# A change to a kernel

A Trainium2 kernel in raw Bass. Each change is traced through the code before it is run; then its result is given, and at the end why.

## The inputs

From the reference program:

~~~python
kernel_name = 'mk_vit_tower_d1_tok_img1024_r4_64fd41'
~~~

The reference program's inputs, by name, type and shape:

~~~text
x: float32 [4, 5, 128, 128]
L0_tok_W: float32 [320, 256]
L0_tok_gamma: float32 [256]
L0_attn_ln_w: float32 [256]
L0_attn_ln_b: float32 [256]
L0_attn_W_qkv: float32 [256, 768]
L0_attn_b_qkv: float32 [768]
L0_attn_W_proj: float32 [256, 256]
L0_attn_b_proj: float32 [256]
L0_ffn_router_w: float32 [256, 8]
L0_ffn_w_in: float32 [8, 256, 256]
L0_ffn_b_in: float32 [8, 256]
L0_ffn_w_out: float32 [8, 256, 256]
L0_ffn_b_out: float32 [8, 256]
~~~

## The kernel

This version passes the check below. Parts that the changes do not touch are left out, as marked.

~~~python
from contextlib import ExitStack
import concourse.bass as bass
from concourse import mybir
F32 = mybir.dt.float32
F32R = mybir.dt.float32r
BF16 = mybir.dt.bfloat16
U32 = mybir.dt.uint32
ALU = mybir.AluOpType
ACT = mybir.ActivationFunctionType
AX = mybir.AxisListType.X
P = 128
B, N, D, H, DH, E = 4, 256, 256, 16, 16, 8
NT = N // P
NC = D // P
KF = 107
NF = 3
EPS = 1e-5
SCALE = DH ** -0.5
Q_PIECE = [0, 0, 1, 1, 0, 2]
K_PIECE = [0, 1, 0, 1, 2, 0]
SLOTS = len(Q_PIECE)
MROW = SLOTS * DH
KSC = MROW + 3
BY_SWDGE = ((1, 0), (1, 2), (1, 5))
G = 4
def build(nc, xT, w_tok, w_attn, w_in, w_out, columns, row_params, b_out, out):
    with ExitStack() as ctx:
        def sb(name, shape, dt=F32):
            return ctx.enter_context(nc.sbuf_tensor(name, shape, dt))
        def sem(name):
            return ctx.enter_context(nc.semaphore(name))
        bank = [ctx.enter_context(nc.psum_tensor(f"bank{i}", [P, 512], F32)) for i in range(8)]
        ps_s, ps_t, ps_l1 = bank[0:2], bank[2:4], bank[4:6]
        ps_l2, ps_x = bank[6], bank[7]
        cols = sb("cols", [P, P + E + 2 * NC + 4 + E * NC])
        at = [0]
        def columns_of(n):
            at[0] += n
            return cols[:, at[0] - n:at[0]]
        ident, iota, lnw, lnb, bqk = (columns_of(n) for n in (P, E, NC, NC, 4))
        bin_ = columns_of(E * NC).rearrange("p (e c) -> p e c", c=NC)
# ... lines 42 to 54 left out
        OV, OP, OR = 4 * P, 4 * P + D, 4 * P + 2 * D
# ... lines 56 to 66 left out
        def part(a):
            used[0] += a * D
            return stage_o[:, used[0] - a * D:used[0]].rearrange("p (a n) -> p a n", a=a)
        oT, weighted = part(G), part(NT)
        acc, g = [part(NT), part(NT)], [part(NC), part(NC)]
# ... lines 72 to 118 left out
        s_lgmax, s_gate, s_gateT, s_accini, s_acc = sem("s_lgmax"), sem("s_gate"), sem("s_gateT"), sem("s_accini"), sem("s_acc")
        s_znhi, s_znlo, s_glo_last = sem("s_znhi"), sem("s_znlo"), sem("s_glo_last")
        s_tok, s_znTp, s_qkp, s_vp = sem("s_tok"), sem("s_znTp"), sem("s_qkp"), sem("s_vp")
        s_S, s_mT, s_ST, s_pv = sem("s_S"), sem("s_mT"), sem("s_ST"), sem("s_pv")
        s_oTp, s_onTp, s_proj, s_x2Tp = sem("s_oTp"), sem("s_onTp"), sem("s_proj"), sem("s_x2Tp")
        s_lgTp, s_lgp, s_gTp, s_bo = sem("s_lgTp"), sem("s_lgp"), sem("s_gTp"), sem("s_bo")
        s_l1, s_l2 = sem("s_l1"), sem("s_l2")
        s_wahi, s_wihi, s_wohi = sem("s_wahi"), sem("s_wihi"), sem("s_wohi")
        s_znT, s_p0, s_qkf, s_exp = sem("s_znT"), sem("s_p0"), sem("s_qkf"), sem("s_exp")
        s_oT, s_othi, s_x2hi, s_lgT, s_ex = sem("s_oT"), sem("s_othi"), sem("s_x2hi"), sem("s_lgT"), sem("s_ex")
        s_mrow, s_identb, s_warm = sem("s_mrow"), sem("s_identb"), sem("s_warm")
        s_gelu, s_ghi, s_weighted = sem("s_gelu"), sem("s_ghi"), sem("s_weighted")
        pool_own, s_ones, s_nhalf, s_rstd = sem("pool_own"), sem("s_ones"), sem("s_nhalf"), sem("s_rstd")
        s_wilo, s_wolo, s_glo = sem("s_wilo"), sem("s_wolo"), sem("s_glo")
        s_rem, s_p1, s_p2 = ([sem(f"s_{n}{i}") for i in range(2)] for n in ("rem", "p1_", "p2_"))
        def stacked(images):
            return 16 * (2 * SLOTS * images - len(BY_SWDGE))
        out_v = out.rearrange("b (t p) d -> b p t d", p=P)
        def half(bk, i):
            return bk[:, i * N:(i + 1) * N]
        def both(bk):
            return bk[:, :].rearrange("p (t n) -> p t n", n=N)
        def two(i):
            return slice(2 * i, 2 * i + 2)
        def ps_tok(b):
            return ps_l2 if b == 1 else ps_x
        def ps_qk(b, i):
            return {(0, 1): ps_l1[0], (1, 0): ps_l2}.get((b, i), ps_x)
        def ps_v(b):
            return {0: ps_l1[1], 1: ps_l2}.get(b, ps_x)
        def ps_pv(b, i):
            return (ps_s if b else ps_l1)[i]
        def ps_expert(b, e):
            return ps_x if b == B - 1 and e % 2 else ps_l2
        ps_last = [ps_x, ps_s[0]]
        def slot(st, s):
            return st[s * DH:(s + 1) * DH, :, :].rearrange("d (h m) n -> d h (m n)", m=2)
        block = ctx.enter_context(nc.Block())
        @block.sync
        def _(sp):
            def load_x(b):
                if b >= 1:
                    sp.wait_ge(s_xlo, b)
                sp.dma_start(x_raw[:], xT[:, :, b * N:(b + 1) * N]).then_inc(d_x, 16)
            def stack(b):
                if b >= 1:
                    sp.wait_ge(s_ST, H * b)
                for i, (st, table) in enumerate(((q_st, Q_PIECE), (k_st, K_PIECE))):
                    for pc in range(3):
                        if pc == 0:
                            sp.wait_ge(s_p0, 2 * b + i + 1)
                        else:
                            sp.wait_ge((s_p1, s_p2)[pc - 1][i], b + 1)
                        for s in range(SLOTS):
                            if table[s] == pc and not (b == 0 and (i, s) in BY_SWDGE):
                                sp.dma_start(slot(st, s), piece[pc][:, two(i), :]).then_inc(d_stack, 16)
            def max_rows(b, hh):
                sp.wait_ge(s_mrow, 2 * b + hh + 1)
                sp.dma_start(q_st[MROW:KSC, hh * 8:hh * 8 + 8, :], m_row[:]).then_inc(d_m[hh], 16)
            sp.dma_start(wt_raw, w_tok).then_inc(d_wt, 16)
            load_x(0)
            sp.dma_start(stage_a[:], w_attn).then_inc(d_wa, 16)
            sp.dma_start(stage_i[:], w_in).then_inc(d_wi, 16)
            load_x(1)
            sp.wait_ge(s_wt, 1)
            sp.dma_start(wo_raw, w_out).then_inc(d_wo, 16)
# ... lines 185 to 202 left out
        def _(pool):
            n_own = [0]
            def link(ins):
                n_own[0] += 1
                ins.then_inc(pool_own, 1)
                pool.wait_ge(pool_own, n_own[0])
            def rsqrt(k):
                pool.wait_ge(s_mv, k + 1)
                link(pool.tensor_scalar(var_eps[:], mv[:, :, 1], EPS, None, ALU.add))
                pool.tensor_tensor(rstd[:], var_eps[:], nhalf[:], ALU.pow).then_inc(s_rstd, 1)
            def g_low(b, e):
                k = E * b + e
                pool.wait_ge(s_gelu, k + 1)
                pool.wait_ge(s_ghi, k + 1)
                if k >= 2:
                    pool.wait_ge(s_l2, k - 1)
                pool.tensor_tensor(g_lo[e % 2][:], g[e % 2][:], g_hi[e % 2][:].bitcast(F32), ALU.subtract).then_inc(s_glo, 1)
            def add_weighted(b, e):
                n_weighted[0] += 1
                pool.wait_ge(s_weighted, n_weighted[0])
                if e == 0:
                    pool.wait_ge(s_accini, b + 1)
                else:
                    pool.wait_ge(s_acc, E * b + e)
                pool.tensor_tensor(acc[b % 2][:], weighted[:], acc[b % 2][:], ALU.add).then_inc(s_acc, 1)
            def wi_low(experts, last=False):
                ins = pool.tensor_tensor(wi_lo[:, experts], wi_raw[:, experts], wi_hi[:, experts].bitcast(F32), ALU.subtract)
                if last:
                    ins.then_inc(s_wilo, 1)
            def wo_low():
                pool.tensor_tensor(wo_lo[:], wo_raw, wo_hi[:].bitcast(F32), ALU.subtract).then_inc(s_wolo, 1)
            n_weighted = [0]
            pool.memset(nhalf[:], -0.5).then_inc(s_nhalf, 1)
            pool.wait_ge(s_nhalf, 1)
            pool.memset(v_aug[:, :, :, DH:2 * DH], 1.0).then_inc(s_ones, 1)
            pool.wait_ge(s_ones, 1)
            pool.memset(k_st[MROW:KSC, :, :], 1.0).then_inc(s_ones, 1)
            pool.wait_ge(s_ones, 2)
            for i in range(3):
                rsqrt(ln_index(0, i))
            pool.wait_ge(s_wihi, 1)
            wi_low(slice(0, 4))
            rsqrt(ln_index(1, 0))
            for i, s in BY_SWDGE:
                pc = (Q_PIECE, K_PIECE)[i][s]
                if pc == 0:
                    pool.wait_ge(s_p0, i + 1)
                else:
                    pool.wait_ge((s_p1, s_p2)[pc - 1][i], 1)
                pool.dma_start(slot((q_st, k_st)[i], s), piece[pc][:, two(i), :]).then_inc(d_stack_pool, 16)
            rsqrt(ln_index(1, 1))
            rsqrt(ln_index(1, 2))
            wi_low(slice(4, E), last=True)
            pool.wait_ge(s_wohi, 1)
            wo_low()
            for t in range(B + 1):
                now, front, moe = t < B, 1 <= t < B - 1, t >= 1
                if moe:
                    g_low(t - 1, 0)
                if t >= 2:
                    add_weighted(t - 2, 7)
                if moe:
                    g_low(t - 1, 1)
                    add_weighted(t - 1, 0)
                    g_low(t - 1, 2)
                    add_weighted(t - 1, 1)
                    g_low(t - 1, 3)
                if front:
                    for i in range(3):
                        rsqrt(ln_index(t + 1, i))
                if moe:
                    g_low(t - 1, 4)
                    g_low(t - 1, 5)
                if now:
                    rsqrt(ln_index(t, 3))
                if moe:
                    g_low(t - 1, 6)
                if moe and now:
                    g_low(t - 1, 7)
        @block.scalar
        def _(act):
            act.dma_start(cols[:], columns).then_inc(d_cols, 16)
            act.dma_start(rowp[:], row_params.partition_broadcast(P)).then_inc(d_rowp, 16)
            act.dma_start(bo[:], b_out).then_inc(d_bo, 16)
            def znT_out(b):
                act.wait_ge(s_znTp, b + 1)
                if b == 0:
                    act.wait_ge(d_cols, 16)
                if b >= 1:
                    act.wait_ge(s_znlo, b)
                    act.wait_ge(s_znhi, b)
                act.activation(znT[:, 0, :], half(ps_tok(b), 0), ACT.Identity, bias=lnb[:, 0:1], scale=lnw[:, 0:1])
                act.activation(znT[:, 1, :], half(ps_tok(b), 1), ACT.Identity, bias=lnb[:, 1:2],
                               scale=lnw[:, 1:2]).then_inc(s_znT, 1)
            def qk_out(b, i):
                act.wait_ge(s_qkp, 2 * b + i + 1)
                if b >= 1:
                    act.wait_ge(d_stack, stacked(b))
                    act.wait_ge(s_rem[i], b)
                for m in range(2):
                    last = act.activation(piece[0][:, 2 * i + m, :], half(ps_qk(b, i), m), ACT.Identity,
                                          bias=bqk[:, 2 * i + m:2 * i + m + 1])
                last.then_inc(s_p0, 1)
                for m in range(2):
                    last = act.activation(qk[:, 2 * i + m, :], half(ps_qk(b, i), m), ACT.Identity,
                                          bias=bqk[:, 2 * i + m:2 * i + m + 1])
                last.then_inc(s_qkf, 1)
            n_warm = [0]
            def load_table(func):
                if n_warm[0]:
                    act.wait_ge(s_warm, n_warm[0])
                else:
                    act.wait_ge(s_nhalf, 1)
                n_warm[0] += 1
                act.activation(warm[:], nhalf[:, 0:1], func).then_inc(s_warm, 1)
            def max_rows_out(b, hh):
                k = 2 * b + hh
                act.wait_ge(s_mT, k + 1)
                if k >= 1:
                    act.wait_ge(d_m[(k - 1) % 2], 16 * ((k - 1) // 2 + 1))
                act.activation(m_row[:], ps_x[0:3 * H // 2, 0:N], ACT.Copy).then_inc(s_mrow, 1)
            def exp(b, h):
                act.wait_ge(s_ST, H * b + h + 1)
                if b == 0 and h == 0:
                    act.wait_ge(s_wilo, 1)
                if H * b + h >= 2 * G:
                    act.wait_ge(s_pv, (H * b + h - 2 * G) // G + 1)
                act.activation(probs[:, h % (2 * G), :, :], both(ps_t[h % 2]), ACT.Exp, scale=SCALE).then_inc(s_exp, 1)
            def o_out(b):
                act.wait_ge(s_pv, G * (b + 1))
                if b == 0:
                    act.wait_ge(s_wolo, 1)
                if b >= 1:
                    act.wait_ge(s_onTp, b)
                for i in range(2):
                    last = act.activation(oT[:, 2 * i:2 * i + 2, :], both(ps_pv(b, i)), ACT.Copy)
                last.then_inc(s_oT, 1)
            def oT_high(b):
                act.wait_ge(s_onTp, b + 1)
                if b >= 1:
                    act.wait_ge(s_proj, b)
                act.activation(oT_hi[:], both(ps_s[0]), ACT.Copy).then_inc(s_othi, 1)
            def x2T_high(b):
                act.wait_ge(s_x2Tp, b + 1)
                if b >= 2:
                    act.wait_ge(s_l1, E * (b - 1))
                act.activation(x2T_hi[b % 2][:], both(ps_t[0]), ACT.Copy).then_inc(s_x2hi, 1)
            def logits(b):
                act.wait_ge(s_lgTp, b + 1)
                if b >= 1:
                    act.wait_ge(s_lgp, b)
                act.activation(lgT, ps_t[1][0:E, 0:N], ACT.Copy).then_inc(s_lgT, 1)
            def logits_exp(b):
                act.wait_ge(s_lgmax, b + 1)
                for tt in range(NT):
                    last = act.activation(ex[:, tt, :], ps_t[0][:, tt * E:(tt + 1) * E], ACT.Exp, bias=lg_max[:, tt:tt + 1])
                last.then_inc(s_ex, 1)
            def gelu(b, e):
                k = E * b + e
                act.wait_ge(s_l1, k + 1)
                if k >= 2:
                    act.wait_ge(s_glo, k - 1)
                for hc in range(NC):
                    last = act.activation(g[e % 2][:, hc, :], half(ps_l1[e % 2], hc), ACT.Gelu_apprx_tanh,
                                          bias=bin_[:, e, hc:hc + 1])
                last.then_inc(s_gelu, 1)
                act.wait_ge(s_gelu, k + 1)
                if k >= 2:
                    act.wait_ge(s_l2, k - 1)
                act.activation(g_hi[e % 2][:], g[e % 2][:], ACT.Copy).then_inc(s_ghi, 1)
            def weigh(b, e):
                act.wait_ge(s_l2, E * b + e + 1)
                if e == 0:
                    act.wait_ge(s_gate, b + 1)
                if b > 0 or e > 0:
                    act.wait_ge(s_acc, E * b + e)
                for tt in range(NT):
                    last = act.activation(weighted[:, tt, :], half(ps_expert(b, e), tt), ACT.Copy,
                                          scale=gate[b % 2][:, tt, e:e + 1])
                last.then_inc(s_weighted, 1)
            act.wait_ge(d_wa, 16)
            act.activation(wa_hi[:, :, 0:OR + E], wa_raw, ACT.Copy).then_inc(s_wahi, 1)
            act.wait_ge(d_wi, 16)
            act.activation(wi_hi[:], wi_raw, ACT.Copy).then_inc(s_wihi, 1)
            act.wait_ge(d_cols, 16)
            act.activation(ident_b[:], ident, ACT.Copy).then_inc(s_identb, 1)
            znT_out(0)
            act.wait_ge(d_wo, 16)
            act.activation(wo_hi[:], wo_raw, ACT.Copy).then_inc(s_wohi, 1)
            qk_out(0, 0)
            qk_out(0, 1)
            for t in range(B + 1):
                now, front, moe = t < B, 1 <= t < B - 1, t >= 1
                if t == 0:
                    znT_out(1)
                if moe:
                    gelu(t - 1, 0)
                if t >= 2:
                    weigh(t - 2, 7)
                if moe:
                    gelu(t - 1, 1)
                    weigh(t - 1, 0)
                if now:
                    max_rows_out(t, 0)
                if moe:
                    gelu(t - 1, 2)
                    weigh(t - 1, 1)
                    gelu(t - 1, 3)
                if moe and now:
                    load_table(ACT.Exp)
                if now:
                    for h in range(H):
                        exp(t, h)
                        if h == (1 if t else 3):
                            max_rows_out(t, 1)
                if moe and now:
                    load_table(ACT.Gelu_apprx_tanh)
                if now:
                    o_out(t)
                if moe:
                    gelu(t - 1, 4)
                if front:
                    znT_out(t + 1)
                if now:
                    oT_high(t)
                if moe:
                    gelu(t - 1, 5)
                if front:
                    qk_out(t + 1, 0)
                if moe:
                    gelu(t - 1, 6)
                if front:
                    qk_out(t + 1, 1)
                if now:
                    x2T_high(t)
                if moe:
                    gelu(t - 1, 7)
                if moe and now:
                    load_table(ACT.Exp)
                if now:
                    logits(t)
                    logits_exp(t)
                    load_table(ACT.Gelu_apprx_tanh)
        @block.vector
        def _(dve):
            n_own = [0]
            def link(ins):
                n_own[0] += 1
                ins.then_inc(dve_own, 1)
                dve.wait_ge(dve_own, n_own[0])
            def moments(src, k, meanwhile=None):
                for tt in range(NT):
                    ins = dve.bn_stats(stats[:, tt, :], src[:, tt, :])
                link(ins)
                if k >= 1:
                    dve.wait_ge(s_rstd, k)
                for tt in range(NT):
                    ins = dve.bn_aggr(mv[:, tt, :], stats[:, tt, :])
                ins.then_inc(s_mv, 1)
                if meanwhile:
                    meanwhile()
                dve.wait_ge(s_rstd, k + 1)
            def normed(dst, src):
                for tt in range(NT):
                    ins = dve.tensor_scalar(dst[:, tt, :], src[:, tt, :], mv[:, tt, 0:1], rstd[:, tt:tt + 1],
                                            ALU.subtract, ALU.mult)
                return ins
            def split_x(b):
                dve.wait_ge(d_x, 16 * (b + 1))
                if b >= 1:
                    dve.wait_ge(s_tok, b)
                link(dve.tensor_copy(x_hi[:], x_raw[:]))
                dve.tensor_tensor(x_lo[:], x_raw[:], x_hi[:].bitcast(F32), ALU.subtract).then_inc(s_xlo, 1)
            def wa_low(cols_, chunk):
                dve.wait_ge(s_wahi, 1)
                dve.tensor_tensor(wa_lo[:, chunk, cols_], wa_raw[:, chunk, cols_], wa_hi[:, chunk, cols_].bitcast(F32),
                                  ALU.subtract).then_inc(s_wa, 1)
            def first_norm(b, meanwhile=None):
                dve.wait_ge(s_tok, b + 1)
                tok = both(ps_tok(b))
                moments(tok, ln_index(b, 0), meanwhile)
                link(normed(z, tok))
                if b == 0:
                    dve.wait_ge(d_rowp, 16)
                for tt in range(NT):
                    ins = dve.tensor_tensor(h0[:, tt, :], z[:, tt, :], gam, ALU.mult)
                link(ins)
            def later_norms(b, meanwhile=(None, None)):
                moments(h0, ln_index(b, 1), meanwhile[0])
                link(normed(z, h0))
                moments(z, ln_index(b, 2), meanwhile[1])
                if b >= 1:
                    dve.wait_ge(s_znTp, b)
                if b >= 2:
                    dve.wait_ge(s_x2Tp, b - 1)
                normed(zn, z).then_inc(s_zn, 1)
            def residual(b):
                dve.wait_ge(s_zn, b + 1)
                link(dve.tensor_tensor(z[:], z[:], h0[:], ALU.add))
                for tt in range(NT):
                    ins = dve.tensor_tensor(resid[b % 2][:, tt, :], z[:, tt, :], bp, ALU.add)
                ins.then_inc(s_resid, 1)
                dve.wait_ge(s_resid, b + 1)
            def zn_split(b):
                dve.wait_ge(s_znT, b + 1)
                if b >= 1:
                    dve.wait_ge(s_vp, b)
                dve.tensor_copy(znT_hi[:], znT[:]).then_inc(s_znhi, 1)
                dve.wait_ge(s_znhi, b + 1)
                dve.tensor_tensor(znT_lo[:], znT[:], znT_hi[:].bitcast(F32), ALU.subtract).then_inc(s_znlo, 1)
# ... lines 513 to 526 left out
            def second_qk_out(i):
                dve.wait_ge(s_qkp, 2 + i + 1)
                dve.wait_ge(d_stack, stacked(1))
                for dst, done in ((piece[0], s_p0), (qk, s_qkf)):
                    for m in range(2):
                        ins = dve.tensor_scalar(dst[:, 2 * i + m, :], half(ps_qk(1, i), m),
                                                bqk[:, 2 * i + m:2 * i + m + 1], None, ALU.add)
                    ins.then_inc(done, 1)
            def v_out(b):
                dve.wait_ge(s_vp, b + 1)
                if b == 0:
                    dve.wait_ge(s_ones, 2)
                    dve.wait_ge(d_rowp, 16)
                if b >= 1:
                    dve.wait_ge(s_pv, G * b)
                for tt in range(NT):
                    ins = dve.tensor_tensor(v_aug[:, tt, :, 0:DH],
                                            half(ps_v(b), tt).rearrange("p (h d) -> p h d", d=DH),
                                            bv.rearrange("p (h d) -> p h d", d=DH), ALU.add)
                ins.then_inc(s_vaug, 1)
            def head_max(b, h):
                dve.wait_ge(s_S, H * b + h + 1)
                dve.tensor_reduce(neg_max[:, :, h], both(ps_s[h % 2]), AX, ALU.max, negate=True).then_inc(s_max, 1)
            def max_piece(b, hh, i):
                k = 2 * b + hh
                whole, pc = neg_max[:, :, 8 * hh:8 * hh + 8], m_piece[hh]
                if i == 0:
                    dve.wait_ge(s_max, H * b + 8 * hh + 8)
                    if b >= 1:
                        dve.wait_ge(s_mT, k - 1)
                    ins = dve.tensor_copy(pc[:, :, 0, :], whole)
                else:
                    dve.wait_ge(s_mp, 4 * k + i)
                if i == 1:
                    ins = dve.tensor_tensor(m_rem[:], whole, pc[:, :, 0, :], ALU.subtract)
                if i == 2:
                    ins = dve.tensor_copy(pc[:, :, 1, :], m_rem[:])
                if i == 3:
                    ins = dve.tensor_tensor(pc[:, :, 2, :], m_rem[:], pc[:, :, 1, :], ALU.subtract)
                ins.then_inc(s_mp, 1)
            def add_expert(b, e):
                k = E * b + e
                dve.wait_ge(s_l2, k + 1)
                a = acc[b % 2]
                if e == 0:
                    dve.wait_ge(s_accini, b + 1)
                else:
                    dve.wait_ge(s_acc, k)
                for tt in range(NT):
                    ins = dve.scalar_tensor_tensor(out=a[:, tt, :], in0=half(ps_expert(b, e), tt), scalar=gate[b % 2][:, tt, e:e + 1],
                                                   in1=a[:, tt, :], op0=ALU.mult, op1=ALU.add)
                ins.then_inc(s_acc, 1)
            def last_g_low():
                dve.wait_ge(s_ghi, E * B)
                dve.wait_ge(s_l2, E * B - 2)
                dve.tensor_tensor(g_lo[1][:], g[1][:], g_hi[1][:].bitcast(F32), ALU.subtract).then_inc(s_glo_last, 1)
            def last_add():
                dve.wait_ge(s_acc, E * B - 1)
                a = acc[(B - 1) % 2]
                for tt in range(NT):
                    dve.wait_ge(s_l2, E * B + tt)
                    dve.scalar_tensor_tensor(out=a[:, tt, :], in0=half(ps_last[tt], 0),
                                             scalar=gate[(B - 1) % 2][:, tt, E - 1:E], in1=a[:, tt, :],
                                             op0=ALU.mult, op1=ALU.add).then_inc(s_acc, 1)
            def normalise(b):
                dve.wait_ge(s_oTp, b + 1)
                heads = [ps_t[tt][:, :].rearrange("p (h d) -> p h d", d=2 * DH) for tt in range(NT)]
                for tt in range(NT):
                    ins = dve.reciprocal(o_rs[:, tt, :], heads[tt][:, :, DH])
                link(ins)
                for tt in range(NT):
                    ins = dve.tensor_tensor(o_n[:, tt, :].rearrange("p (h d) -> p h d", d=DH), heads[tt][:, :, 0:DH],
                                            o_rs[:, tt, :].unsqueeze(2).to_broadcast([P, H, DH]), ALU.mult)
                ins.then_inc(s_on, 1)
            def oT_low(b):
                dve.wait_ge(s_othi, b + 1)
                dve.tensor_tensor(oT_lo[:], both(ps_s[0]), oT_hi[:].bitcast(F32), ALU.subtract).then_inc(s_otlo, 1)
            def attn_out(b, meanwhile):
                h1 = acc[b % 2]
                dve.wait_ge(s_proj, b + 1)
                if b >= 2:
                    dve.wait_ge(d_out, 16 * (b - 1))
                dve.tensor_tensor(h1[:], both(ps_s[1]), resid[b % 2][:], ALU.add).then_inc(s_h1, 1)
                dve.wait_ge(s_h1, b + 1)
                moments(h1, ln_index(b, 3), meanwhile)
                dve.wait_ge(s_znTp, min(b + 2, B))
                if b >= 1:
                    dve.wait_ge(s_x2Tp, b)
                normed(x2, h1).then_inc(s_x2, 1)
            def x2T_low(b):
                dve.wait_ge(s_x2hi, b + 1)
                dve.tensor_tensor(x2T_lo[b % 2][:], both(ps_t[0]), x2T_hi[b % 2][:].bitcast(F32),
                                  ALU.subtract).then_inc(s_x2lo, 1)
            def logits_max(b):
                dve.wait_ge(s_lgp, b + 1)
                lg = ps_t[0][:, 0:NT * E].rearrange("p (t e) -> p t e", e=E)
                dve.tensor_reduce(lg_max[:], lg, AX, ALU.max, negate=True).then_inc(s_lgmax, 1)
# ... lines 624 to 643 left out
            def gates_transposed(b):
                dve.wait_ge(s_gTp, b + 1)
                dve.tensor_copy(gateT, ps_t[1][0:E, 0:N]).then_inc(s_gateT, 1)
            def first_acc(b):
                dve.wait_ge(s_bo, b + 1)
                dve.tensor_tensor(acc[b % 2][:], both(ps_t[0]), acc[b % 2][:], ALU.add).then_inc(s_accini, 1)
            dve.wait_ge(d_wt, 16)
            dve.tensor_copy(wt_hi[:], wt_raw[:]).then_inc(s_half, 1)
            dve.wait_ge(d_x, 16)
            dve.tensor_copy(x_hi[:], x_raw[:]).then_inc(s_half, 1)
            dve.wait_ge(s_half, 2)
            dve.tensor_tensor(wt_lo[:], wt_raw[:], wt_hi[:].bitcast(F32), ALU.subtract).then_inc(s_wt, 1)
            dve.tensor_tensor(x_lo[:], x_raw[:], x_hi[:].bitcast(F32), ALU.subtract).then_inc(s_xlo, 1)
            link(dve.memset(wa_hi[:, :, OR + E:OR + P].bitcast(F32), 0.0))
            link(dve.memset(wa_lo[:, :, OR + E:OR + P].bitcast(F32), 0.0))
            first_norm(0, lambda: wa_low(slice(0, OV), slice(0, 1)))
            later_norms(0, (lambda: wa_low(slice(0, OV), slice(1, 2)), lambda: split_x(1)))
            residual(0)
            wa_low(slice(OV, OR + E), slice(0, NC))
            zn_split(0)
            first_norm(1)
            pieces(0, 0)
            pieces(0, 1)
            v_out(0)
            later_norms(1, (None, lambda: (head_max(0, 0), head_max(0, 1))))
            for t in range(B + 1):
                now, front, moe = t < B, 1 <= t < B - 1, t >= 1
                def heads(h, t=t):
                    if t == 1:
                        h = h + 8 if h < 8 else H
                    if t < B and h < H:
                        head_max(t, h)
                        head_max(t, h + 1)
                if t == 1:
                    for i in range(4):
                        max_piece(1, 0, i)
                if t:
                    heads(0)
                heads(2)
                if moe:
                    gates_transposed(t - 1)
                heads(4)
                if moe:
                    first_acc(t - 1)
                heads(6)
                for i in range(4):
                    if now and t != 1:
                        max_piece(t, 0, i)
                    if t < B and t != 1:
                        head_max(t, 8 + i)
                heads(12)
                heads(14)
                if now:
                    for i in range(4):
                        max_piece(t, 1, i)
                if moe:
                    add_expert(t - 1, 2)
                if front:
                    first_norm(t + 1)
                    later_norms(t + 1)
                    residual(t + 1)
                if t == 0:
                    zn_split(1)
                    residual(1)
                    for i in range(2):
                        second_qk_out(i)
                        pieces(1, i)
                if t + 2 < B:
                    split_x(t + 2)
                if t == 0:
                    v_out(1)
                if now:
                    normalise(t)
                if moe:
                    add_expert(t - 1, 3)
                if front:
                    zn_split(t + 1)
                if now:
                    oT_low(t)
                if moe:
                    add_expert(t - 1, 4)
                if now:
                    attn_out(t, (lambda b=t + 1: pieces(b, 0)) if front else (lambda: head_max(1, 0)) if t == 0 else None)
                if t == 0:
                    head_max(1, 1)
                if moe:
                    add_expert(t - 1, 5)
                if front:
                    pieces(t + 1, 1)
# ... lines 733 to 737 left out
                if moe and now:
                    add_expert(t - 1, 6)
                if front:
                    v_out(t + 1)
# ... lines 742 to 750 left out
            last_g_low()
            add_expert(B - 1, 6)
            last_add()
        @block.tensor
        def _(pe):
            def product(o, pairs):
                for i, (w, x) in enumerate(pairs):
                    mm = pe.matmul(o, w, x, start=(i == 0), stop=(i == len(pairs) - 1))
                return mm
            def three(w_hi, w_lo, x_hi_, x_lo_):
                return [(w_hi, x_hi_), (w_lo, x_hi_), (w_hi, x_lo_)]
            def tok(b):
                if b == 0:
                    pe.wait_ge(s_half, 2)
                else:
                    pe.wait_ge(s_xlo, b + 1)
                if b >= 2:
                    pe.wait_ge(s_mrow, 2 * b)
                for tt in range(NT):
                    c = slice(tt * P, (tt + 1) * P)
                    for i, (x, w) in enumerate(((x_hi, wt_hi), (x_hi, wt_lo), (x_lo, wt_hi))):
# ... lines 772 to 775 left out
                        for c3 in range(NF):
                            mm = pe.matmul(half(ps_tok(b), tt), x[:, c3, c], w[:, c3, :],
                                           start=(i + c3 == 0), stop=(i == 2 and c3 == NF - 1))
                mm.then_inc(s_tok, 1)
            def zn_transposes(b):
                pe.wait_ge(s_zn, b + 1)
                if b == 0:
                    pe.wait_ge(d_cols, 16)
                for c in range(NC):
                    for tt in range(NT):
                        mm = pe.transpose(ps_tok(b)[:, c * N + tt * P:c * N + (tt + 1) * P],
                                          zn[:, tt, c * P:(c + 1) * P], ident)
                mm.then_inc(s_znTp, 1)
            def qk_product(b, i):
                if i == 0:
                    pe.wait_ge(s_znhi, b + 1)
                    pe.wait_ge(s_znlo, b + 1)
                    if b == 0:
                        pe.wait_ge(s_wa, 2)
                elif b == 1:
                    pe.wait_ge(s_mrow, 2)
                elif b >= 2:
                    pe.wait_ge(s_qkf, 2 * b + 1)
                for m in range(2):
                    cs = slice((2 * i + m) * P, (2 * i + m + 1) * P)
                    mm = product(half(ps_qk(b, i), m), [
                        pr for c in range(NC)
                        for pr in three(wa_hi[:, c, cs], wa_lo[:, c, cs], znT_hi[:, c, :], znT_lo[:, c, :])])
                mm.then_inc(s_qkp, 1)
            def v_product(b):
# ... lines 806 to 811 left out
                for tt in range(NT):
                    t_ = slice(tt * P, (tt + 1) * P)
                    mm = product(half(ps_v(b), tt), [
                        pr for c in range(NC)
                        for pr in three(znT_hi[:, c, t_], znT_lo[:, c, t_], wa_hi[:, c, OV:OP], wa_lo[:, c, OV:OP])])
                mm.then_inc(s_vp, 1)
            def scores(b, h):
# ... lines 819 to 826 left out
                for tt in range(NT):
                    mm = pe.matmul(half(ps_s[h % 2], tt), q_st[0:MROW, h, tt * P:(tt + 1) * P],
                                   k_st[0:MROW, h, :], start=True, stop=True)
                mm.then_inc(s_S, 1)
            def max_transposes(b, hh):
# ... lines 832 to 834 left out
                if hh == 1:
                    pe.wait_ge(s_mrow, 2 * b + 1)
                elif b < 2:
                    pe.wait_ge(s_qkf, 3 * b + 1)
                else:
                    pe.wait_ge(s_vaug, b + 1)
                for tt in range(NT):
# ... lines 842 to 845 left out
            def scores_t(b, h):
# ... lines 847 to 854 left out
                for tt in range(NT):
                    mm = pe.matmul(half(ps_t[h % 2], tt), k_st[0:KSC, h, tt * P:(tt + 1) * P],
                                   q_st[0:KSC, h, :], start=True, stop=True)
                mm.then_inc(s_ST, 1)
            def pv(b, gr):
                pe.wait_ge(s_exp, H * b + G * (gr + 1))
                if gr == 0:
                    pe.wait_ge(s_vaug, b + 1)
                    if b == 0:
                        pe.wait_ge(s_qkf, 2)
                    else:
                        pe.wait_ge(s_max, H * (b + 1))
                for tt in range(NT):
# ... lines 868 to 873 left out
            def o_transposes(b):
                pe.wait_ge(s_oT, b + 1)
                pe.wait_ge(s_exp, H * (b + 1))
                for tt in range(NT):
                    for gr in range(G):
                        mm = pe.transpose(ps_t[tt][:, gr * P:(gr + 1) * P], oT[:, gr, tt * P:(tt + 1) * P], ident)
                mm.then_inc(s_oTp, 1)
            def on_transposes(b):
                pe.wait_ge(s_on, b + 1)
                for c in range(NC):
                    for tt in range(NT):
                        mm = pe.transpose(ps_s[0][:, c * N + tt * P:c * N + (tt + 1) * P],
                                          o_n[:, tt, c * P:(c + 1) * P], ident)
                mm.then_inc(s_onTp, 1)
            def projection(b):
                pe.wait_ge(s_othi, b + 1)
                pe.wait_ge(s_otlo, b + 1)
                for tt in range(NT):
                    t_ = slice(tt * P, (tt + 1) * P)
                    mm = product(half(ps_s[1], tt), [
                        pr for c in range(NC)
                        for pr in three(oT_hi[:, c, t_], oT_lo[:, c, t_], wa_hi[:, c, OP:OR], wa_lo[:, c, OP:OR])])
                mm.then_inc(s_proj, 1)
            def x2_transposes(b):
                pe.wait_ge(s_x2, b + 1)
                for c in range(NC):
                    for tt in range(NT):
                        mm = pe.transpose(ps_t[0][:, c * N + tt * P:c * N + (tt + 1) * P],
                                          x2[:, tt, c * P:(c + 1) * P], ident)
                mm.then_inc(s_x2Tp, 1)
            def router(b):
                pe.wait_ge(s_x2hi, b + 1)
                pe.wait_ge(s_x2lo, b + 1)
                rt = slice(OR, OR + P)
                product(ps_t[1][:, 0:N], [
                    pr for c in range(NC)
                    for pr in three(wa_hi[:, c, rt], wa_lo[:, c, rt], x2T_hi[b % 2][:, c, :], x2T_lo[b % 2][:, c, :])
                ]).then_inc(s_lgTp, 1)
            def logits_transposes(b):
                pe.wait_ge(s_lgT, b + 1)
                for tt in range(NT):
                    mm = pe.transpose(ps_t[0][:, tt * E:(tt + 1) * E], lgT[:, tt * P:(tt + 1) * P], ident[0:E, 0:E])
                mm.then_inc(s_lgp, 1)
            def gate_transposes(b):
                pe.wait_ge(s_gate, b + 1)
                for tt in range(NT):
                    mm = pe.transpose(ps_t[1][0:E, tt * P:(tt + 1) * P], gate[b % 2][:, tt, :], ident)
                mm.then_inc(s_gTp, 1)
            def b_out_product(b):
                pe.wait_ge(s_gateT, b + 1)
                if b == 0:
                    pe.wait_ge(d_bo, 16)
                for tt in range(NT):
                    mm = pe.matmul(half(ps_t[0], tt), gateT[:, tt * P:(tt + 1) * P], bo[:], start=True, stop=True)
                mm.then_inc(s_bo, 1)
            def layer1(b, e):
                k = E * b + e
                if k == 0:
                    pe.wait_ge(s_wilo, 1)
                    pe.wait_ge(s_oT, 1)
                if k >= 2:
                    pe.wait_ge(s_gelu, k - 1)
                for hc in range(NC):
                    hs = slice(hc * P, (hc + 1) * P)
                    mm = product(half(ps_l1[e % 2], hc), [
                        pr for c in range(NC)
                        for pr in three(wi_hi[:, e, c, hs], wi_lo[:, e, c, hs],
                                        x2T_hi[b % 2][:, c, :], x2T_lo[b % 2][:, c, :])])
                mm.then_inc(s_l1, 1)
            def layer2(b, e):
                k = E * b + e
                pe.wait_ge(s_ghi, k + 1)
                if k == 0:
                    pe.wait_ge(s_wolo, 1)
                    pe.wait_ge(s_vaug, 2)
                last = k == E * B - 1
                pending = k - 2 if b == B - 1 and e >= 2 else k - 1
                if pending >= 0:
                    if pending % E in BY_POOL:
                        pe.wait_ge(s_weighted, weighted_before(pending) + 1)
                    else:
                        pe.wait_ge(s_acc, pending + 1)
                for tt in range(NT):
                    t_ = slice(tt * P, (tt + 1) * P)
                    o = half(ps_last[tt], 0) if last else half(ps_expert(b, e), tt)
                    for i, (hc, w) in enumerate([(hc, w) for w in (wo_hi, wo_lo) for hc in range(NC)]):
                        pe.matmul(o, g_hi[e % 2][:, hc, t_], w[:, e, hc, :], start=(i == 0), stop=False)
                    if last:
                        pe.wait_ge(s_glo_last, 1)
                    else:
                        pe.wait_ge(s_glo, k + 1)
                    for hc in range(NC):
                        mm = pe.matmul(o, g_lo[e % 2][:, hc, t_], wo_hi[:, e, hc, :], start=False, stop=(hc == NC - 1))
                    if last or tt == NT - 1:
                        mm.then_inc(s_l2, 1)
            tok(0)
            zn_transposes(0)
            tok(1)
            qk_product(0, 0)
            qk_product(0, 1)
            v_product(0)
            for t in range(B + 1):
                now, front, moe = t < B, 1 <= t < B - 1, t >= 1
                def heads(h, t=t):
                    if t == 1:
                        h = h + 8 if h < 8 else H
                    if t < B and h < H:
                        scores(t, h)
                        scores(t, h + 1)
                if t != 1:
                    heads(0)
                if t >= 2:
                    layer1(t - 1, 0)
                    layer1(t - 1, 1)
                if t == 1:
                    heads(0)
                    max_transposes(1, 0)
                    layer2(0, 0)
                heads(2)
                if t == 0:
                    zn_transposes(1)
                if t == 1:
                    layer1(0, 2)
                if moe:
                    gate_transposes(t - 1)
                heads(4)
                if moe:
                    b_out_product(t - 1)
                heads(6)
                if t >= 2:
                    layer2(t - 1, 0)
                heads(8)
                if t >= 2:
                    layer1(t - 1, 2)
                heads(10)
                if moe:
                    layer2(t - 1, 1)
                if now and t != 1:
                    max_transposes(t, 0)
                heads(12)
                if moe:
                    layer1(t - 1, 3)
                heads(14)
                if moe and not now:
                    layer2(t - 1, 2)
                if now:
                    for pair in range(H // 2):
                        scores_t(t, 2 * pair)
                        scores_t(t, 2 * pair + 1)
                        if pair == 0 and moe:
                            layer2(t - 1, 2)
                        if pair == (0 if t else 1):
                            max_transposes(t, 1)
                        if pair == 0 and moe:
                            layer1(t - 1, 4)
                        if pair == 1 and front:
                            tok(t + 1)
                        if pair in (2, 4) and t == 0:
                            qk_product(1, (2, 4).index(pair))
                        if pair == 4 and moe:
                            layer1(t - 1, 5)
                        if pair in (3, 5, 7):
                            pv(t, pair // 2 - 1)
                    pv(t, G - 1)
                    if t == 0:
                        v_product(1)
                if moe and not now:
                    layer1(t - 1, 4)
                if moe:
                    layer2(t - 1, 3)
                if moe and not now:
                    layer1(t - 1, 5)
                if now:
                    o_transposes(t)
                if front:
                    zn_transposes(t + 1)
                if moe:
                    layer1(t - 1, 6)
                if now:
                    on_transposes(t)
# ... lines 1054 to 1057 left out
                if now:
                    projection(t)
                if moe and not now:
                    layer1(t - 1, 7)
                if moe:
                    layer2(t - 1, 5)
                if front:
                    qk_product(t + 1, 1)
                if moe and now:
                    layer1(t - 1, 7)
                if t == 0:
                    scores(1, 0)
                    scores(1, 1)
                if now:
                    x2_transposes(t)
                if t == 0:
                    scores(1, 2)
                    scores(1, 3)
                if front:
                    v_product(t + 1)
                if moe and now:
                    layer2(t - 1, 6)
                if now:
                    router(t)
                if t == 0:
                    scores(1, 4)
                if now:
                    logits_transposes(t)
                if t == 0:
                    layer1(0, 0)
                    scores(1, 5)
                    scores(1, 6)
                    layer1(0, 1)
                    scores(1, 7)
                if moe and not now:
                    layer2(t - 1, 6)
                if moe:
                    layer2(t - 1, 7)
BY_POOL = (0, 1, 7)
def weighted_before(k):
    return sum(j % E in BY_POOL for j in range(k))
def ln_index(b, i):
    if i < 3:
        return i if b == 0 else 3 + 4 * (b - 1) + i
    return 3 + 4 * b + (3 if b + 1 < B else 0)
def kernel(x, L0_tok_W, L0_tok_gamma, L0_attn_ln_w, L0_attn_ln_b, L0_attn_W_qkv, L0_attn_b_qkv,
           L0_attn_W_proj, L0_attn_b_proj, L0_ffn_router_w, L0_ffn_w_in, L0_ffn_b_in, L0_ffn_w_out,
           L0_ffn_b_out):
    import numpy as np
    import concourse.bacc as bacc
    from concourse.bass_utils import run_bass_kernel_spmd
    f = lambda a: np.asarray(a)
    patches = f(x).reshape(B, 5, 16, 8, 16, 8).transpose(1, 3, 5, 0, 2, 4).reshape(320, B * N)
    def chunks(a):
        padded = np.zeros((KF * NF, a.shape[1]), a.dtype)
        padded[:320] = a
        return padded.reshape(NF, KF, -1).transpose(1, 0, 2)
    def rows(a):
        return a.reshape(NC, P, -1).transpose(1, 0, 2)
    wqkv, bqkv = f(L0_attn_W_qkv), f(L0_attn_b_qkv)
    order = lambda a: a.reshape(-1, 2, 8, 2, DH).transpose(0, 1, 3, 4, 2)
    f32 = np.float32
    arrays = {
        "xT": chunks(patches),
        "w_tok": chunks(f(L0_tok_W)),
        "w_attn": np.concatenate([rows(order(wqkv[:, :2 * D]).reshape(D, 4 * P)), rows(wqkv[:, 2 * D:]),
                                  rows(f(L0_attn_W_proj)), rows(f(L0_ffn_router_w))], 2).reshape(P, -1),
        "w_in": f(L0_ffn_w_in).reshape(E, NC, P, D).transpose(2, 0, 1, 3).reshape(P, -1),
        "w_out": f(L0_ffn_w_out).reshape(E, NC, P, D).transpose(2, 0, 1, 3),
        "columns": np.concatenate([
            np.eye(P, dtype=f32), np.tile(np.arange(E, dtype=f32), (P, 1)),
            f(L0_attn_ln_w).reshape(NC, P).T, f(L0_attn_ln_b).reshape(NC, P).T,
# ... lines 1130 to 1136 left out
    for name, a in arrays.items():
        ins[name + "_dram"] = np.ascontiguousarray(a)
        args.append(nc.dram_tensor(name + "_dram", a.shape, mybir.dt.from_np(a.dtype), kind="ExternalInput").ap())
    args.append(nc.dram_tensor("out_dram", (B, N, D), F32, kind="ExternalOutput").ap())
    build(nc, *args)
    r = run_bass_kernel_spmd(nc, [ins], core_ids=[0])
    return r.results[0]["out_dram"]
~~~

## The check

Each version is built for the chip and then run in the instruction-level simulator with its race detector on. The run must end, and the outputs must be finite and agree with the reference within bounds. A version can fail by a data race, a semaphore race, a deadlock, NaN or inf, wrong values, a read of memory that it has not written, or a refusal by the build. The simulator fills memory that was never written with NaN and refuses most reads of bytes that still belong to an earlier tile.

## Change 1, to the kernel above

~~~diff
--- before.py
+++ after.py
@@ -150,6 +150,8 @@
             return (ps_s if b else ps_l1)[i]
         def ps_expert(b, e):
             return ps_x if b == B - 1 and e % 2 else ps_l2
+        def ps_hidden(b, e):
+            return (*ps_l1, ps_s[1])[e % 3] if b == B - 1 else ps_l1[e % 2]
         ps_last = [ps_x, ps_s[0]]
         def slot(st, s):
             return st[s * DH:(s + 1) * DH, :, :].rearrange("d (h m) n -> d h (m n)", m=2)
@@ -263,9 +265,11 @@
                     add_weighted(t - 2, 7)
                 if moe:
                     g_low(t - 1, 1)
-                    add_weighted(t - 1, 0)
+                    if now:
+                        add_weighted(t - 1, 0)
                     g_low(t - 1, 2)
-                    add_weighted(t - 1, 1)
+                    if now:
+                        add_weighted(t - 1, 1)
                     g_low(t - 1, 3)
                 if front:
                     for i in range(3):
@@ -363,7 +367,7 @@
                 if k >= 2:
                     act.wait_ge(s_glo, k - 1)
                 for hc in range(NC):
-                    last = act.activation(g[e % 2][:, hc, :], half(ps_l1[e % 2], hc), ACT.Gelu_apprx_tanh,
+                    last = act.activation(g[e % 2][:, hc, :], half(ps_hidden(b, e), hc), ACT.Gelu_apprx_tanh,
                                           bias=bin_[:, e, hc:hc + 1])
                 last.then_inc(s_gelu, 1)
                 act.wait_ge(s_gelu, k + 1)
@@ -401,12 +405,14 @@
                     weigh(t - 2, 7)
                 if moe:
                     gelu(t - 1, 1)
-                    weigh(t - 1, 0)
+                    if now:
+                        weigh(t - 1, 0)
                 if now:
                     max_rows_out(t, 0)
                 if moe:
                     gelu(t - 1, 2)
-                    weigh(t - 1, 1)
+                    if now:
+                        weigh(t - 1, 1)
                     gelu(t - 1, 3)
                 if moe and now:
                     load_table(ACT.Exp)
@@ -437,10 +443,10 @@
                     x2T_high(t)
                 if moe:
                     gelu(t - 1, 7)
-                if moe and now:
-                    load_table(ACT.Exp)
                 if now:
                     logits(t)
+                    if moe:
+                        load_table(ACT.Exp)
                     logits_exp(t)
                     load_table(ACT.Gelu_apprx_tanh)
         @block.vector
@@ -696,6 +702,9 @@
                 if now:
                     for i in range(4):
                         max_piece(t, 1, i)
+                if moe and not now:
+                    add_expert(t - 1, 0)
+                    add_expert(t - 1, 1)
                 if moe:
                     add_expert(t - 1, 2)
                 if front:
@@ -931,11 +940,13 @@
                 if k == 0:
                     pe.wait_ge(s_wilo, 1)
                     pe.wait_ge(s_oT, 1)
-                if k >= 2:
+                if b == B - 1 and e >= 2:
+                    pe.wait_ge(s_gelu, k - 2)
+                elif k >= 2:
                     pe.wait_ge(s_gelu, k - 1)
                 for hc in range(NC):
                     hs = slice(hc * P, (hc + 1) * P)
-                    mm = product(half(ps_l1[e % 2], hc), [
+                    mm = product(half(ps_hidden(b, e), hc), [
                         pr for c in range(NC)
                         for pr in three(wi_hi[:, e, c, hs], wi_lo[:, e, c, hs],
                                         x2T_hi[b % 2][:, c, :], x2T_lo[b % 2][:, c, :])])
@@ -948,8 +959,8 @@
                     pe.wait_ge(s_vaug, 2)
                 last = k == E * B - 1
                 pending = k - 2 if b == B - 1 and e >= 2 else k - 1
-                if pending >= 0:
-                    if pending % E in BY_POOL:
+                if pending >= 0 and not (b == B - 1 and e == 1):
+                    if by_pool(pending):
                         pe.wait_ge(s_weighted, weighted_before(pending) + 1)
                     else:
                         pe.wait_ge(s_acc, pending + 1)
@@ -996,6 +1007,8 @@
                     layer1(0, 2)
                 if moe:
                     gate_transposes(t - 1)
+                if t == B:
+                    layer1(t - 1, 2)
                 heads(4)
                 if moe:
                     b_out_product(t - 1)
@@ -1003,7 +1016,7 @@
                 if t >= 2:
                     layer2(t - 1, 0)
                 heads(8)
-                if t >= 2:
+                if 2 <= t < B:
                     layer1(t - 1, 2)
                 heads(10)
                 if moe:
@@ -1094,8 +1107,10 @@
                 if moe:
                     layer2(t - 1, 7)
 BY_POOL = (0, 1, 7)
+def by_pool(k):
+    return k % E in BY_POOL and k < E * (B - 1)
 def weighted_before(k):
-    return sum(j % E in BY_POOL for j in range(k))
+    return sum(by_pool(j) for j in range(k))
 def ln_index(b, i):
     if i < 3:
         return i if b == 0 else 3 + 4 * (b - 1) + i
~~~

### Trace

Step 1. The hunks in order.
- New `ps_hidden(b, e)`: for b = 3 it rotates `ps_l1[0]`, `ps_l1[1]`, `ps_s[1]` by e % 3; otherwise `ps_l1[e % 2]`.
- Pool: `add_weighted(t-1, 0)` and `(t-1, 1)` only when `now`, so none at t = 4 (`s_acc`, `s_weighted`, `acc`).
- Scalar: `gelu` reads `ps_hidden`; `weigh(t-1, 0/1)` only when `now`; the Exp table load moves after `logits`.
- Vector: at t = 4, `add_expert(3, 0)` and `(3, 1)` are added (`acc[1]`, `gate[1]`, `s_acc`).
- Tensor: `layer1` for b = 3, e >= 2 waits `s_gelu` k-2 and writes `ps_hidden`; `layer2` drops its pending wait at (3, 1) and uses `by_pool`; `layer1(3, 2)` moves ahead of `b_out_product(3)`.
- Module: `by_pool(k)` excludes k >= 24; `weighted_before` counts with it.

Step 2. Does the hidden rotation reuse a bank too early? For b = 3 the banks by e = 0..7 are l1[0], l1[1], s[1], l1[0], l1[1], s[1], l1[0], l1[1]. At e = 0 (k = 24) the wait is `s_gelu` 23, so gelu 22 (b = 2, e = 6, l1[0]) is done. At e = 1 it is 24, gelu 23 on l1[1]. At e = 3 (k = 27) it is 25, so gelu 24 on l1[0] is done. At e = 5 (k = 29) it is 27, gelu 26 on s[1]. At e = 7 (k = 31) it is 29, gelu 28 on l1[1]. Each matches the previous reader of its bank.

Step 3. Who last touched `ps_s[1]` before `layer1(3, 2)`? `projection(3)` writes it and `attn_out(3)` reads it, with `.then_inc(s_h1, 1)` followed by `dve.wait_ge(s_h1, b + 1)`. The later `normed(x2, h1).then_inc(s_x2, 1)` is awaited by `x2_transposes(3)` with `pe.wait_ge(s_x2, b + 1)`, ahead of `layer1(3, 2)` on the tensor queue. The bank is free. `ps_last[1]` is `ps_s[0]`, another bank. `gelu` is a ScalarE read of PSUM, which the Trainium skill's PSUM page permits.

Step 4. Are the `g` buffers still guarded? `gelu(3, 2)` waits `s_glo` 25, `g_hi` waits `s_l2` 25, and `g_low(3, 2)` waits `s_l2` 25. These use e % 2 and did not change.

Step 5. Is `layer2(3, 1)` without a pending wait safe on `ps_x`? For b = 2 every expert uses `ps_l2`. The last earlier printed user of `ps_x` is the maximum for image 3: `max_rows_out(3, 1)` reads it. On the scalar queue it comes after `exp(3, 1)` and before `exp(3, 2)`; `pv(3, 0)` waits `s_exp` 52, an increment of the later `exp(3, 3)`. ScalarE is strict FIFO by the Trainium skill's TensorE page, and each exp increments on completion. The read precedes the write to `ps_x`. `max_transposes` is partly left out, but its reader is printed.

Step 6. The remaining `layer2` waits. (3, 0): pending 23 is by pool; `weighted_before(23)` = 3 + 3 + 2 = 8, so `s_weighted` 9, which is `weigh(2, 7)`, the ninth. `ps_l2` is free. (3, 2): pending 24 is not by pool, so `s_acc` 25. (3, 3): `s_acc` 26 for `ps_x`. (3, 7): pending 29, `s_acc` 30, for `ps_x`. The pool's own counter reaches 9 at `add_weighted(2, 7)` and stops, in agreement with the removed calls.

Step 7. Can it deadlock? At t = 4 the tensor queue runs layer1 0, 1, gate transposes, layer1 2, bias product, layer2 0, layer2 1, layer1 3, layer2 2. The vector queue runs `gates_transposed`, `first_acc`, then `add_expert(3, 0)` on `s_l2` 25 and `(3, 1)` on `s_l2` 26. `layer2(3, 1)` needs no add, and `layer2(3, 2)` needs the first add. No cycle is seen.

Step 8. What do the removed scalar and pool blocks take with them? `weigh(3, 0)` held `act.wait_ge(s_acc, E * b + e)` = 24, and `add_weighted(3, 0)` stood behind `add_weighted(2, 7)` on the pool queue. Either put the 25th increment after the 24th. The replacement for e == 0 is:
`dve.wait_ge(s_l2, k + 1)` with 25, and `dve.wait_ge(s_accini, b + 1)` with 4.
It does not wait for `s_acc` 24. Is there another order from `add_weighted(2, 7)` on the pool to `add_expert(3, 0)` on the vector engine?

Step 9. Follow `s_l2` 25 back. `layer2(3, 0)` waits `s_ghi` 25 (`gelu(3, 0)`), `s_weighted` 9 (`weigh(2, 7)`) and `s_glo` 25 (`g_low(3, 0)`). The pool order at t = 4 is `g_low(3, 0)`, `add_weighted(2, 7)`, `g_low(3, 1)`, so `s_glo` 25 is raised before the add; only 26 would follow it. `s_weighted` 9 says the scalar product is ready, which starts the pool add rather than ending it. `gelu(3, 0)` and `layer1(3, 0..2)` wait on `s_gelu`, `s_glo` 23 and `s_l2` 23, all earlier. `s_accini` 4 is the vector engine's own, fed by `s_bo` and the gate chain, which do not need image 2's last add. So the pool's add and `layer2(3, 0)` plus `add_expert(3, 0)` both run from `s_weighted` 9 with nothing between them.

Step 10. What follows? `acc[0]` (image 2) and `acc[1]` (image 3) are different buffers, so these two adds do not collide. But `s_acc` stands at 23 and both increment it unordered. The value 24 may come from `add_weighted(2, 7)` or from the first `add_expert(3, 0)`. A consumer waiting for image 2's full sum needs 24, and that can be met while the pool still writes `acc[0]`. The output wait lies in left-out lines, so its exact line is not quoted.

Step 11. Do later waits repair it? `add_expert(3, 1)` and `layer2(3, 2)` wait for 25, which needs both increments whichever comes first, so image 3's sum holds. Those waits come after the vector increment and do not order it with the pool's.

Step 12. The remaining places. `add_expert(3, 0)` reads `gate[1]` after `gates_transposed(3)` waited `s_gTp`, whose producer waited `s_gate` 4. `scalar_tensor_tensor` has one PSUM tensor, one SBUF tensor and a [P, 1] scalar, which is legal. In the table move, `logits` uses Copy, which the skill's ScalarE page lists as filler in every set, and `logits_exp` still follows the Exp load.

Step 13. Banks, buffers and counts close; the one thing open is the 24th and 25th increments of `s_acc`, raised by two engines with no order. It is present on every schedule as a missing order, though the pool would usually win in time. The forecast is a semaphore race; the overtaken read of `acc[0]` would be its consequence. The residual doubt is a left-out vector wait on `s_acc` 24.

Verdict before the run: it fails with a semaphore race (chance of passing: 12 in 100).

### Result

The version failed with a semaphore race.

~~~text
SemaphoreRace: DVE (I-1795) increments semaphore 133:s_acc from 24 to 25 and is not ordered after SP (I-157)'s wait for it >= 24, which can be met by Pool (I-370) (incremented it to 24) and also by this update: on hardware the wait may pass after either.
~~~

## Trying a fix

Steps 8 to 10 found this fault: in `add_expert(3, 0)` the DVE update of `s_acc` from 24 to 25 has no order after Pool's increment to 24 in `add_weighted(2, 7)`, so SP's wait for 24 is ambiguous. The missing wait belongs there.

~~~diff
--- before.py
+++ after.py
@@ -577,6 +577,5 @@
                 if e == 0:
                     dve.wait_ge(s_accini, b + 1)
-                else:
-                    dve.wait_ge(s_acc, k)
+                dve.wait_ge(s_acc, k)
                 for tt in range(NT):
                     ins = dve.scalar_tensor_tensor(out=a[:, tt, :], in0=half(ps_expert(b, e), tt), scalar=gate[b % 2][:, tt, e:e + 1],
~~~

`add_expert(3, 0)` now waits for `s_acc` 24, so its increment to 25 follows the one that SP's wait counts. The new risk is a cycle, but `add_weighted(2, 7)` needs `s_weighted` 9, `s_acc` 23 and, through `g_low(3, 0)`, `s_gelu` 25, `s_ghi` 25 and `s_l2` 23, none of which needs this vector add. Every other call keeps its waits. A second fault hidden in left-out lines is the remaining doubt. Chance of passing: 91 in 100.

The patched version passed the check.

The run confirms that with the wait for `s_acc` 24 in `add_expert(3, 0)` no race remains and nothing deadlocks in the simulator; the patched version was not run on a chip. The patch cures the fault. It gives up the overlap of that vector add with Pool's `add_weighted(2, 7)`, and keeps every hunk of the change. A wait for `s_acc` 24 in `layer2(3, 0)` would give the order through `s_l2` 25, but would hold back the tensor queue.

## Why change 1 failed

The rule behind the message: a wait for at least a count must not be meetable by an increment that is ordered neither after it nor after the increments that it counted. In the passing kernel `weigh(3, 0)` waited for the last add of image 2 before it fed the next one, and both adds stood on the Pool queue. A chip could be harmed (not run): SP could likely go on to send image 2 while Pool still writes `acc[0]`; the SP lines are left out.

The trace in hindsight. Steps 8 to 10 decided it and hold. Recounted: `weighted_before(23)` is 8, so `s_weighted` 9 is `weigh(2, 7)`; `layer2(3, 2)` waits `s_acc` 25, `layer2(3, 7)` waits 30, and `pv(3, 0)` waits `s_exp` 52. Step 10 inferred the consumer from left-out lines; the message confirms an SP wait at 24. Step 13's doubt about an unseen vector wait is settled, since the message finds DVE's update unordered, and the patched version, which adds just that wait, passes. Its "the pool would usually win in time" goes further than one run can show: in the failing run Pool did come first, but nothing shows how often that holds on a chip.

To carry over. When an accumulation step moves to another engine, list the waits and the queue order that leave with the removed producer. For each wait on the shared counter that does not count the new increment, check that this increment is ordered after that wait, or after the increments that the wait counts. Following the event that starts the previous add gives neither order.
